# A change to a kernel

A Trainium2 kernel in Tile for eight cores. Each change is traced through the code before it is run; then its result is given, and at the end why.

## The inputs

From the reference program:

~~~python
kernel_name = 'mk_decoder_postln_d1_seqx_r8_d5aff5'
~~~

The reference program's inputs, by name, type and shape, before any split over the cores:

~~~text
x: bfloat16 [64, 64, 256]
ctx_2048: bfloat16 [64, 64, 256]
mask_1xSxS2_ff0: bfloat16 [1, 64, 64]
L0_attn_qkv: bfloat16 [256, 768]
L0_attn_o_proj: bfloat16 [256, 256]
L0_attn_gamma: bfloat16 [256]
L0_attn_beta: bfloat16 [256]
L0_xattn_Wq: bfloat16 [256, 2048]
L0_xattn_bq: bfloat16 [2048]
L0_xattn_Wk: bfloat16 [256, 512]
L0_xattn_bk: bfloat16 [512]
L0_xattn_Wv: bfloat16 [256, 512]
L0_xattn_bv: bfloat16 [512]
L0_xattn_Wo: bfloat16 [2048, 256]
L0_xattn_qn_w: bfloat16 [128]
L0_xattn_kn_w: bfloat16 [128]
L0_ffn_gate_w: bfloat16 [64, 256]
L0_ffn_gu_w: bfloat16 [64, 128, 256]
L0_ffn_dp_w: bfloat16 [64, 256, 64]
L0_ffn_sh_gate_w: bfloat16 [64, 256]
L0_ffn_sh_up_w: bfloat16 [64, 256]
L0_ffn_sh_down_w: bfloat16 [256, 64]
L0_ffn_sh_gate1_w: bfloat16 [1, 256]
~~~

## The kernel

This version passes the check below.

~~~python
import math
from contextlib import ExitStack
import concourse.bass as bass
from concourse import mybir
from concourse.kernels.custom_comms.mesh import tile_mesh_allgather_device
F32 = mybir.dt.float32
BF = mybir.dt.bfloat16
I32 = mybir.dt.int32
ALU = mybir.AluOpType
AF = mybir.ActivationFunctionType
AX = mybir.AxisListType
GROUPS = [list(range(8))]
SH = ("core_a", "core_b", "hbm")
NT = 4
def input_shard_spec():
    return {
        "x": (SH, None, None),
        "ctx_2048": (SH, None, None),
        "L0_ffn_gu_w": (None, SH, None),
        "L0_ffn_dp_w": (None, SH, None),
    }
def interleave(*gens):
    gens = list(gens)
    while gens:
        for g in list(gens):
            if next(g, "end") == "end":
                gens.remove(g)
def lock(*gens, skew=0):
    live = dict(enumerate(gens))
    step = 0
    while live:
        w = 0
        for t in list(live):
            if step >= t * skew:
                r = next(live[t], "end")
                if r == "end":
                    del live[t]
                else:
                    w += r or 0
        step += 1
        yield w
def chain(*gens):
    for g in gens:
        yield from g
def run(main, *fillers):
    for _ in main:
        for g, n in fillers:
            for _ in range(n):
                next(g, None)
def kernel(tc, ins, outs):
    nc = tc.nc
    out = outs[0]
    V, S, G, T = nc.vector, nc.scalar, nc.gpsimd, nc.tensor
    with ExitStack() as st:
        sb = st.enter_context(tc.sbuf_pool(name="const", bufs=1))
        wk = st.enter_context(tc.sbuf_pool(name="work", bufs=2))
        w4 = st.enter_context(tc.sbuf_pool(name="work4", bufs=4))
        w1 = st.enter_context(tc.sbuf_pool(name="work1", bufs=1))
        wb = st.enter_context(tc.sbuf_pool(name="big", bufs=6))
        wa = st.enter_context(tc.sbuf_pool(name="big2", bufs=2))
        wm = st.enter_context(tc.sbuf_pool(name="mid", bufs=5))
        psT = st.enter_context(tc.psum_pool(name="psT", bufs=1))
        psA = st.enter_context(tc.psum_pool(name="psA", bufs=3))
        psG = st.enter_context(tc.psum_pool(name="psG", bufs=3))
        psO = st.enter_context(tc.psum_pool(name="psO", bufs=1))
        S.preload_act_table_set("natural_log_exp_and_others")
        tpb = psT.tile([128, 2, 512], BF, name="tpb")
        tpn = [0]
        def tp_tile(shape):
            tpn[0] += 1
            n = math.prod(shape[1:])
            ap = tpb[0:shape[0], tpn[0] % 2, 0:n]
            return ap.rearrange("p (a b) -> p a b", a=shape[1]) if len(shape) == 3 else ap
        def load(name, shape, src, eng=None, dt=BF):
            t = sb.tile(shape, dt, name=name)
            (eng or nc.sync).dma_start(out=t[:], in_=src)
            return t
        xf = ins["x"].rearrange("b s h -> (b s) h")
        x_sb = load("x_sb", [128, NT, 256], xf.rearrange("(t p) h -> p t h", p=128))
        rows = sb.tile([6, 128], BF, name="rows")
        S.dma_start(out=rows[0:2, :], in_=ins["L0_attn_gamma"].rearrange("(k p) -> k p", p=128))
        S.dma_start(out=rows[2:4, :], in_=ins["L0_attn_beta"].rearrange("(k p) -> k p", p=128))
        qkv = load("qkv", [128, 2, 768], ins["L0_attn_qkv"].rearrange("(k p) n -> p k n", p=128))
        ctx = load("ctx", [128, NT, 256], ins["ctx_2048"].rearrange("b s h -> (b s) h").rearrange("(t p) h -> p t h", p=128))
        rows2 = sb.tile([4, 128], BF, name="rows2")
        S.dma_start(out=rows2[0:1, :], in_=ins["L0_xattn_qn_w"][:].unsqueeze(0))
        S.dma_start(out=rows2[1:2, :], in_=ins["L0_xattn_kn_w"][:].unsqueeze(0))
        S.dma_start(out=rows2[2:4, :], in_=ins["L0_ffn_sh_gate1_w"].rearrange("o (k p) -> (o k) p", p=128))
        Wk = load("Wk", [128, 2, 512], ins["L0_xattn_Wk"].rearrange("(k p) n -> p k n", p=128))
        brow = sb.tile([128, 3072], BF, name="brow")
        V.memset(brow[:], 0.0)
        G.dma_start(out=brow[0:1, 2048:2560], in_=ins["L0_xattn_bk"][:].unsqueeze(0))
        G.dma_start(out=brow[0:1, 2560:3072], in_=ins["L0_xattn_bv"][:].unsqueeze(0))
        G.dma_start(out=brow[0:1, 0:2048], in_=ins["L0_xattn_bq"][:].unsqueeze(0))
        msk = sb.tile([128, 64], BF, name="msk")
        for i in range(2):
            G.dma_start(out=msk[i * 64:(i + 1) * 64, :], in_=ins["mask_1xSxS2_ff0"][0])
        Wv = load("Wv", [128, 2, 512], ins["L0_xattn_Wv"].rearrange("(k p) n -> p k n", p=128))
        wo1 = load("wo1", [128, 2, 256], ins["L0_attn_o_proj"].rearrange("(k p) n -> p k n", p=128))
        gun = w1.tile([128, 8, 256], BF, name="gun")
        dpn = w1.tile([128, 32, 64], BF, name="dpn")
        gv = ins["L0_ffn_gu_w"].rearrange("e (q j) h -> j e q h", j=2)
        for j in range(2):
            nc.sync.dma_start(out=gun[j * 64:(j + 1) * 64, :, :], in_=gv[j])
        Wq = w1.tile([128, 2, 2048], BF, name="Wq", tag="wqe")
        nc.sync.dma_start(out=Wq[:], in_=ins["L0_xattn_Wq"].rearrange("(k p) n -> p k n", p=128))
        for j in range(2):
            nc.sync.dma_start(out=dpn[j * 64:(j + 1) * 64, :, :], in_=ins["L0_ffn_dp_w"][:, :, :])
        Wo = load("Wo", [128, 16, 256], ins["L0_xattn_Wo"].rearrange("(k p) n -> p k n", p=128))
        gwn = load("gwn", [64, 256], ins["L0_ffn_gate_w"][:, :])
        shn = sb.tile([128, 256], BF, name="shn")
        nc.sync.dma_start(out=shn[0:64, :], in_=ins["L0_ffn_sh_gate_w"][:, :])
        nc.sync.dma_start(out=shn[64:128, :], in_=ins["L0_ffn_sh_up_w"][:, :])
        shd = load("shd", [128, 2, 64], ins["L0_ffn_sh_down_w"].rearrange("(k p) i -> p k i", k=2))
        ident = sb.tile([128, 128], BF, name="ident")
        G.memset(ident[:], 0.0)
        G.affine_select(out=ident[:], in_=ident[:], compare_op=ALU.not_equal, fill=1.0, base=0,
                        pattern=[[-1, 128]], channel_multiplier=1)
        cm = sb.tile([128, 128], F32, name="cm")
        G.memset(cm[:], 0.0)
        G.affine_select(out=cm[:], in_=cm[:], compare_op=ALU.is_ge, fill=-1e30, base=0,
                        pattern=[[-1, 128]], channel_multiplier=1)
        G.affine_select(out=cm[:, 0:64], in_=cm[:, 0:64], compare_op=ALU.is_ge, fill=-1e30, base=63,
                        pattern=[[0, 64]], channel_multiplier=-1)
        ones = sb.tile([128, 1], BF, name="ones")
        V.memset(ones[:], 1.0)
        orow = sb.tile([128, 128], BF, name="orow")
        V.memset(orow[:], 1.0)
        e5 = sb.tile([128, 1], F32, name="e5")
        V.memset(e5[:], 1e-5)
        e6 = sb.tile([128, 1], F32, name="e6")
        V.memset(e6[:], 1e-6)
        mhalf = sb.tile([128, 4], F32, name="mhalf")
        V.memset(mhalf[:], -0.5)
        grp = {"kind": None, "prev": [], "cur": []}
        def act(kind, *a, **kw):
            i = S.activation(*a, **kw).ins
            if kind != grp["kind"]:
                grp["kind"], grp["prev"], grp["cur"] = kind, grp["cur"], []
            grp["cur"].append(i)
            for p in grp["prev"]:
                tc.add_manual_dep(i, p.name, mybir.DependencyInfo(mybir.DependencyClass.NoSync,
                                                                  mybir.DependencyReason.DATA), reason="act table group")
        def rstd_of(dst, var, eps, scale=1.0):
            act("E", dst, var, AF.Ln, bias=eps[:], scale=scale)
            act("E", dst, dst, AF.Exp, scale=-0.5)
        def pow_rstd(x, n, sfx=""):
            rs = w4.tile([128, n], F32, name=f"pw{n}{sfx}")
            G.tensor_tensor(out=rs[:], in0=x, in1=mhalf[:, 0:n], op=ALU.pow)
            return rs
        def ln_stats(y, table=False, sfx=""):
            stt = w4.tile([128, 6], F32, name="bnst" + sfx)
            V.bn_stats(out=stt[:], in_=y)
            mv = w4.tile([128, 2], F32, name="bnmv" + sfx)
            V.bn_aggr(out=mv[:], in_=stt[:])
            if not table:
                V.tensor_scalar(out=mv[:, 1:2], in0=mv[:, 1:2], scalar1=1e-5, scalar2=None, op0=ALU.add)
                return mv, pow_rstd(mv[:, 1:2], 1, sfx)
            rs = w4.tile([128, 1], F32, name="bnrs" + sfx)
            rstd_of(rs[:], mv[:, 1:2], e5)
            return mv, rs
        def ln_apply(eng, dst, y, mv, rs):
            eng.tensor_scalar(out=dst, in0=y, scalar1=mv[:, 0:1], scalar2=rs[:], op0=ALU.subtract, op1=ALU.mult)
        tpp = tp_tile([128, 6])
        T.transpose(tpp[:], rows[:], ident[0:6, 0:6])
        prA = sb.tile([128, 6], F32, name="prA")
        V.tensor_copy(out=prA[:, 0:4], in_=tpp[:, 0:4])
        gam = [prA[:, k:k + 1] for k in range(2)]
        bet = [prA[:, 2 + k:3 + k] for k in range(2)]
        xnT = sb.tile([128, 2, 512], BF, name="xnT")
        x2x = w1.tile([128, NT, 256], BF, name="x2x")
        qk1 = w1.tile([128, 4, 512], BF, name="qk1")
        v1 = sb.tile([128, NT, 256], BF, name="v1")
        def ring(t, kind, shape, dt):
            if t >= 2:
                return psG.tile(shape, dt, name="gu", tag="gu")
            return tp_tile(shape) if kind == "tp" else psA.tile(shape, dt, name=kind, tag=kind)
        def self_pre(t):
            xn = wk.tile([128, 256], BF, name="xn")
            mv, rs = ln_stats(x_sb[:, t, :], t < 2, "f" if t > 1 else "")
            ln_apply(V, xn[:], x_sb[:, t, :], mv, rs)
            G.tensor_tensor(out=x2x[:, t, :], in0=x_sb[:, t, :], in1=x_sb[:, t, :], op=ALU.add)
            yield
            tp = ring(t, "tp", [128, 2, 128], BF)
            for k in range(2):
                T.transpose(tp[:, k, :], xn[:, k * 128:(k + 1) * 128], ident[:])
            for k in range(2):
                V.tensor_scalar(out=xnT[:, k, t * 128:(t + 1) * 128], in0=tp[:, k, :], scalar1=gam[k],
                                scalar2=bet[k], op0=ALU.mult, op1=ALU.add)
            yield
        def self_proj(P):
            cs = slice(P * 256, P * 256 + 256)
            for m in range(2):
                ps = ring(2 * P, "mm", [128, 2, 256], F32)
                for n in range(2):
                    for k in range(2):
                        T.matmul(ps[:, n, :], lhsT=qkv[:, k, (m * 2 + n) * 128:(m * 2 + n + 1) * 128],
                                 rhs=xnT[:, k, cs], start=k == 0, stop=k == 1)
                S.copy(qk1[:, 2 * m:2 * m + 2, cs], ps[:])
            yield
            ps = ring(2 * P, "mm", [128, 2, 256], F32)
            for u in range(2):
                t = P * 2 + u
                for k in range(2):
                    T.matmul(ps[:, u, :], lhsT=xnT[:, k, t * 128:(t + 1) * 128],
                             rhs=qkv[:, k, 512:768], start=k == 0, stop=k == 1)
            S.copy(v1[:, P * 2:P * 2 + 2, :], ps[:])
            yield
        x1f = sb.tile([128, NT, 256], F32, name="x1f")
        x1 = sb.tile([128, NT, 256], BF, name="x1")
        x2 = x1f
        x2T = sb.tile([128, 2, 512], BF, name="x2T")
        WT = sb.tile([128, 512], BF, name="WT")
        sg = sb.tile([128, NT], F32, name="sg")
        def self_tile(t):
            ts = slice(t * 128, (t + 1) * 128)
            sps = ring(t, "mm", [128, 128], F32)
            for k in range(2):
                T.matmul(sps[:], lhsT=qk1[:, k, ts], rhs=qk1[:, 2 + k, ts], start=k == 0, stop=k == 1)
            ssb = wk.tile([128, 128], F32, name="ssb")
            V.scalar_tensor_tensor(out=ssb[:], in0=sps[:], scalar=1.0 / 16, in1=cm[:], op0=ALU.mult, op1=ALU.add)
            mx = w4.tile([128, 1], F32, name="mx1")
            V.tensor_reduce(out=mx[:], in_=ssb[:], axis=AX.X, op=ALU.max, negate=True)
            yield
            p1 = wk.tile([128, 128], BF, name="p1")
            sm = w4.tile([128, 1], F32, name="sm1")
            act("E", p1[:], ssb[:], AF.Exp, bias=mx[:], accum_out=sm[:])
            V.reciprocal(out=sm[:], in_=sm[:])
            tp = ring(t, "tp", [128, 128], BF)
            T.transpose(tp[:], p1[:], ident[:])
            pT = wk.tile([128, 128], BF, name="pT1")
            V.tensor_copy(out=pT[:], in_=tp[:])
            yield
            aps = ring(t, "mm", [128, 2, 128], F32)
            for k in range(2):
                T.matmul(aps[:, k, :], lhsT=v1[:, t, k * 128:(k + 1) * 128], rhs=pT[:], start=True, stop=True)
            aT = wk.tile([128, 2, 128], BF, name="aT1")
            S.copy(aT[:], aps[:])
            yield
            ops = ring(t, "mm", [128, 256], F32)
            for k in range(2):
                T.matmul(ops[:], lhsT=aT[:, k, :], rhs=wo1[:, k, :], start=k == 0, stop=k == 1)
            y = wk.tile([128, 256], F32, name="yf")
            V.scalar_tensor_tensor(out=y[:], in0=ops[:], scalar=sm[:], in1=x2x[:, t, :], op0=ALU.mult, op1=ALU.add)
            mv, rs = ln_stats(y[:], t < 2, "f" if t > 1 else "")
            ln_apply(V, x1[:, t, :], y[:], mv, rs)
            ln_apply(V, x1f[:, t, :], y[:], mv, rs)
            yield
        tpp = tp_tile([128, 4])
        T.transpose(tpp[:], rows2[:], ident[0:4, 0:4])
        prB = sb.tile([128, 4], F32, name="prB")
        V.tensor_copy(out=prB[:], in_=tpp[:])
        wqk = sb.tile([128, 1], F32, name="wqk")
        V.tensor_tensor(out=wqk[:], in0=prB[:, 0:1], in1=prB[:, 1:2], op=ALU.mult)
        guT = sb.tile([128, 8, 2048], BF, name="guT")
        dpT = sb.tile([128, 8, 1024], BF, name="dpT")
        def expert_weights():
            gul = w1.tile([128, 2, 8, 128], BF, name="gul")
            for k in range(2):
                for h in range(2):
                    tp = psO.tile([128, 4, 128], BF, name="mo", tag="mo")
                    for q in range(4):
                        T.transpose(tp[:, q, :], gun[:, h * 4 + q, k * 128:(k + 1) * 128], ident[:])
                    S.copy(gul[:, k, h * 4:h * 4 + 4], tp[:])
                    yield
            tile_mesh_allgather_device(tc, guT[:], gul[:].rearrange("p k q e -> p (k q e)"), "R p f -> S p R f",
                                       replica_groups=GROUPS)
            dpl = w1.tile([128, 32, 32], BF, name="dpl")
            for j in range(2):
                js = slice(j * 64, (j + 1) * 64)
                G.tensor_copy(out=dpl[js], in_=dpn[js].rearrange("p h (q j) -> p j q h", j=2)[:, j])
            tile_mesh_allgather_device(tc, dpT[:], dpl[:].rearrange("p q h -> p (q h)"), "R p f -> S p R f",
                                       replica_groups=GROUPS)
            yield
        guv = guT[:].rearrange("p r (k q e) -> p r k q e", k=2, q=8)
        dpv = dpT[:].rearrange("p r (q h) -> p q r h", q=32)
        ctxT = sb.tile([128, 2, 512], BF, name="ctxT")
        kT = sb.tile([128, 4, 512], BF, name="kT")
        v2 = sb.tile([128, NT, 512], BF, name="v2")
        def kv_tile(t):
            ts = slice(t * 128, (t + 1) * 128)
            tp = psG.tile([128, 2, 128], BF, name="gu", tag="gu")
            for k in range(2):
                T.transpose(tp[:, k, :], ctx[:, t, k * 128:(k + 1) * 128], ident[:])
            V.tensor_copy(out=ctxT[:, :, ts], in_=tp[:])
            yield
            ps = psG.tile([128, 4, 128], F32, name="gu", tag="gu")
            psf = ps[:].rearrange("p k d -> p (k d)")
            T.matmul(psf, lhsT=orow[:], rhs=brow[:, 2048:2560], start=True, stop=False)
            for k in range(2):
                T.matmul(psf, lhsT=ctxT[:, k, ts], rhs=Wk[:, k, :], start=False, stop=k == 1)
            ksq = wk.tile([128, 4, 128], BF, name="ksq")
            S.activation(ksq[:], ps[:], AF.Square)
            kss = w4.tile([128, 4], F32, name="kss")
            V.tensor_reduce(out=kss[:], in_=ksq[:], axis=AX.X, op=ALU.add)
            V.tensor_scalar(out=kss[:], in0=kss[:], scalar1=128e-6, scalar2=None, op0=ALU.add)
            kss = pow_rstd(kss[:], 4)
            kn = wk.tile([128, 4, 128], BF, name="kn")
            V.tensor_tensor(out=kn[:], in0=ps[:], in1=kss[:].unsqueeze(2).to_broadcast([128, 4, 128]), op=ALU.mult)
            yield
            tp = psG.tile([128, 4, 128], BF, name="gu", tag="gu")
            for k in range(4):
                T.transpose(tp[:, k, :], kn[:, k, :], ident[:])
            S.activation(kT[:, :, ts], tp[:], AF.Copy, scale=wqk[:])
            ps = psG.tile([128, 512], F32, name="gu", tag="gu")
            T.matmul(ps[:], lhsT=orow[:], rhs=brow[:, 2560:3072], start=True, stop=False)
            for k in range(2):
                T.matmul(ps[:], lhsT=ctxT[:, k, ts], rhs=Wv[:, k, :], start=False, stop=k == 1)
            S.copy(v2[:, t, :], ps[:])
            yield
        gwT = sb.tile([128, 2, 65], BF, name="gwT")
        shT = sb.tile([128, 2, 128], BF, name="shT")
        sdT = sb.tile([64, 2, 128], BF, name="sdT")
        def small_weights():
            tp = psO.tile([128, 2, 64], BF, name="mo", tag="mo")
            for k in range(2):
                T.transpose(tp[:, k, :], gwn[:, k * 128:(k + 1) * 128], ident[0:64, 0:64])
            V.tensor_copy(out=gwT[:, :, 0:64], in_=tp[:])
            V.tensor_copy(out=gwT[:, :, 64], in_=prB[:, 2:4])
            tp = psO.tile([128, 2, 128], BF, name="mo", tag="mo")
            for k in range(2):
                T.transpose(tp[:, k, :], shn[:, k * 128:(k + 1) * 128], ident[:])
            V.tensor_copy(out=shT[:], in_=tp[:])
            sps = psO.tile([64, 2, 128], BF, name="mo", tag="mo")
            for k in range(2):
                T.transpose(sps[:, k, :], shd[:, k, :], ident[:])
            V.tensor_copy(out=sdT[:], in_=sps[:])
            yield
        def cross_tile(t):
            def early(shape):
                return (psA if t < 2 else psG).tile(shape, F32, name="mm", tag="mm" if t < 2 else "gu")
            tp = tp_tile([128, 2, 128]) if t < 2 else psG.tile([128, 2, 128], BF, name="gu", tag="gu")
            for k in range(2):
                T.transpose(tp[:, k, :], x1[:, t, k * 128:(k + 1) * 128], ident[:])
            x1T = wk.tile([128, 2, 128], BF, name="x1T")
            V.tensor_copy(out=x1T[:], in_=tp[:])
            yield 0.5
            qT = wb.tile([128, 2, 16, 64], BF, name="qT", tag="b")
            sq = wb.tile([128, 2, 16, 64], BF, name="sq", tag="b")
            for g in range(4):
                ps = early([128, 4, 128])
                for h in range(4):
                    hh = slice((g * 4 + h) * 128, (g * 4 + h + 1) * 128)
                    T.matmul(ps[:, h, :], lhsT=brow[:, hh], rhs=orow[:], start=True, stop=False)
                    for k in range(2):
                        T.matmul(ps[:, h, :], lhsT=Wq[:, k, hh], rhs=x1T[:, k, :], start=False, stop=k == 1)
                qs = qT[:, :, g * 4:(g + 1) * 4, :]
                S.copy(qs.rearrange("p b h s -> p h b s"), ps[:].rearrange("p h (b s) -> p h b s", b=2))
                (V if g else G).tensor_tensor(out=sq[:, :, g * 4:(g + 1) * 4, :], in0=qs, in1=qs, op=ALU.mult)
                if g % 2:
                    yield 1.0
            ss = early([128, 8, 2])
            for j in range(8):
                for b in range(2):
                    T.matmul(ss[:, j, b:b + 1], lhsT=sq[:, b, 2 * j:2 * j + 2, :].rearrange("p h s -> p (h s)"),
                             rhs=ones[:], start=True, stop=True)
            rq = w4.tile([128, 16], F32, name="rq")
            rstd_of(rq[:], ss[:].rearrange("p j b -> p (j b)"), e6, 1.0 / 128)
            yield 1.0
            s2 = wb.tile([128, 16, 64], F32, name="s2", tag="b")
            for hf in range(2):
                ps = psA.tile([128, 8, 64], F32, name="mm", tag="mm")
                for jj in range(4):
                    j = hf * 4 + jj
                    for b in range(2):
                        T.matmul(ps[:, jj * 2 + b, :],
                                 lhsT=qT[:, b, 2 * j:2 * j + 2, :].rearrange("p h s -> p (h s)"),
                                 rhs=kT[:, j // 2, t * 128 + b * 64:t * 128 + b * 64 + 64], start=True, stop=True)
                h8 = slice(hf * 8, hf * 8 + 8)
                V.tensor_tensor(out=s2[:, h8, :], in0=ps[:],
                                in1=rq[:, h8].unsqueeze(2).to_broadcast([128, 8, 64]), op=ALU.mult)
                G.tensor_tensor(out=s2[:, h8, :], in0=s2[:, h8, :],
                                in1=msk[:].unsqueeze(1).to_broadcast([128, 8, 64]), op=ALU.add)
                yield 1.0
            mx = w4.tile([128, 16], F32, name="mx2")
            p = wm.tile([128, 16, 64], BF, name="p2", tag="m")
            sm = w4.tile([128, 16], F32, name="sm2")
            pT = wm.tile([128, 8, 128], BF, name="pT2", tag="m")
            for hf in range(2):
                h8 = slice(hf * 8, hf * 8 + 8)
                V.tensor_reduce(out=mx[:, h8], in_=s2[:, h8, :], axis=AX.X, op=ALU.max, negate=t < 2 and hf == 1)
                if t > 1 or hf == 0:
                    V.tensor_tensor(out=s2[:, h8, :], in0=s2[:, h8, :],
                                    in1=mx[:, h8].unsqueeze(2).to_broadcast([128, 8, 64]), op=ALU.subtract)
                yield 1.5
            act("E", p[:, 0:8, :], s2[:, 0:8, :], AF.Exp)
            if t > 1:
                act("E", p[:, 8:16, :], s2[:, 8:16, :], AF.Exp)
            else:
                for i in range(8, 16):
                    act("E", p[:, i, :], s2[:, i, :], AF.Exp, bias=mx[:, i:i + 1])
            yield 0.0
            for hf in range(2):
                h8 = slice(hf * 8, hf * 8 + 8)
                V.tensor_reduce(out=sm[:, h8], in_=p[:, h8, :], axis=AX.X, op=ALU.add)
                V.reciprocal(out=sm[:, h8], in_=sm[:, h8])
                G.tensor_tensor(out=p[:, h8, :], in0=p[:, h8, :],
                                in1=sm[:, h8].unsqueeze(2).to_broadcast([128, 8, 64]), op=ALU.mult)
            yield 1.5
            for hf in range(2):
                tp = tp_tile([128, 4, 128])
                for jj in range(4):
                    j = hf * 4 + jj
                    T.transpose(tp[:, jj, :], p[:, 2 * j:2 * j + 2, :].rearrange("p b e -> p (b e)"), ident[:])
                S.copy(pT[:, hf * 4:hf * 4 + 4, :], tp[:])
            yield 1.0
            aT = wa.tile([128, 16, 128], BF, name="aT2", tag="a")
            for kp in range(2):
                pss = [psA.tile([128, 2, 256], F32, name="mm", tag="mm") for b in range(2)]
                for kk in range(2):
                    kv = kp * 2 + kk
                    for b in range(2):
                        T.matmul(pss[b][:, kk, :], lhsT=v2[b * 64:b * 64 + 64, t, kv * 128:(kv + 1) * 128],
                                 rhs=pT[b * 64:b * 64 + 64, 2 * kv:2 * kv + 2, :].rearrange("p j c -> p (j c)"),
                                 start=True, stop=True)
                for b in range(2):
                    o = aT[:, kp * 8:kp * 8 + 8, b * 64:b * 64 + 64]
                    i = pss[b][:].rearrange("p k (h s) -> p (k h) s", s=64)
                    S.copy(o, i)
            yield 1.0
            ops = psA.tile([128, 256], F32, name="mm", tag="mm")
            for h in range(16):
                T.matmul(ops[:], lhsT=aT[:, h, :], rhs=Wo[:, h, :], start=h == 0, stop=h == 15)
            y = wk.tile([128, 256], F32, name="y")
            V.tensor_tensor(out=y[:], in0=ops[:], in1=x1f[:, t, :], op=ALU.add)
            mv, rs = ln_stats(y[:])
            x2b = wk.tile([128, 256], BF, name="x2b")
            ln_apply(V, x2b[:], y[:], mv, rs)
            ln_apply(V, x2[:, t, :], y[:], mv, rs)
            yield 1.5
            ts = slice(t * 128, (t + 1) * 128)
            tp = tp_tile([128, 2, 128])
            for k in range(2):
                T.transpose(tp[:, k, :], x2b[:, k * 128:(k + 1) * 128], ident[:])
            V.tensor_copy(out=x2T[:, :, ts], in_=tp[:])
            lps = psA.tile([128, 65], F32, name="mm", tag="mm")
            for k in range(2):
                T.matmul(lps[:], lhsT=x2T[:, k, ts], rhs=gwT[:, k, :], start=k == 0, stop=k == 1)
            lg = wk.tile([128, 65], F32, name="lg")
            V.tensor_copy(out=lg[:], in_=lps[:])
            yield 0.5
            m8 = w4.tile([128, 8], F32, name="m8")
            V.max(out=m8[:], in_=lg[:, 0:64])
            zap = wk.tile([128, 64], F32, name="zap")
            V.match_replace(out=zap[:], in_to_replace=m8[:], in_values=lg[:, 0:64], imm_value=-1e30)
            V.tensor_tensor(out=zap[:], in0=zap[:], in1=lg[:, 0:64], op=ALU.not_equal)
            nm = w4.tile([128, 1], F32, name="nm")
            de = wk.tile([128, 64], F32, name="de")
            sgt = sg[:, t:t + 1]
            if t < 2:
                V.tensor_scalar(out=nm[:], in0=m8[:, 0:1], scalar1=-1.0, scalar2=None, op0=ALU.mult)
                act("E", de[:], lg[:, 0:64], AF.Exp, bias=nm[:])
                V.tensor_scalar(out=sgt, in0=lg[:, 64:65], scalar1=-80.0, scalar2=None, op0=ALU.max)
                act("E", sgt, sgt, AF.Exp, scale=-1.0)
                V.tensor_scalar(out=sgt, in0=sgt, scalar1=1.0, scalar2=None, op0=ALU.add)
                V.reciprocal(out=sgt, in_=sgt)
            else:
                V.tensor_scalar(out=nm[:], in0=m8[:, 0:1], scalar1=-0.5, scalar2=None, op0=ALU.mult)
                th = wk.tile([128, 65], F32, name="ee")
                act("S", th[:, 0:64], lg[:, 0:64], AF.Tanh, bias=nm[:], scale=0.5)
                act("S", th[:, 64:65], lg[:, 64:65], AF.Tanh, scale=0.5)
                V.tensor_scalar(out=sgt, in0=th[:, 64:65], scalar1=0.5, scalar2=0.5, op0=ALU.mult, op1=ALU.add)
                V.tensor_scalar(out=de[:], in0=th[:, 0:64], scalar1=-1.0, scalar2=1.0, op0=ALU.mult, op1=ALU.add)
                V.reciprocal(out=de[:], in_=de[:])
                V.scalar_tensor_tensor(out=de[:], in0=th[:, 0:64], scalar=1.0, in1=de[:], op0=ALU.add, op1=ALU.mult)
            V.tensor_tensor(out=de[:], in0=de[:], in1=zap[:], op=ALU.mult)
            s8 = w4.tile([128, 1], F32, name="s8")
            V.tensor_reduce(out=s8[:], in_=de[:], axis=AX.X, op=ALU.add)
            V.reciprocal(out=s8[:], in_=s8[:])
            w = wk.tile([128, 2, 64], BF, name="w")
            V.tensor_scalar(out=w[:], in0=de[:].unsqueeze(1).to_broadcast([128, 2, 64]), scalar1=s8[:],
                            scalar2=None, op0=ALU.mult)
            yield 1.0
            tp = tp_tile([128, 128])
            T.transpose(tp[:], w[:].rearrange("p j e -> p (j e)"), ident[:])
            V.tensor_copy(out=WT[:, ts], in_=tp[:])
            yield 0.5
        outv = out.rearrange("b s h -> (b s) h").rearrange("(r t p) h -> p r t h", r=8, t=NT)
        def moe(t0, nt):
            hs = slice(t0 * 128, (t0 + nt) * 128)
            N = nt * 128
            nq = 2 // nt
            st = {}
            def gu_tile(n, shape=(128, 2, 256)):
                if t0 and n % 5 > 1:
                    return psA.tile(list(shape), F32, name="gu", tag="mm")
                return psG.tile(list(shape), F32, name="gu", tag="gu")
            def shared():
                gus = gu_tile(0, (64, 2, N))
                for g in range(2):
                    for k in range(2):
                        T.matmul(gus[:, g, :], lhsT=shT[:, k, g * 64:(g + 1) * 64], rhs=x2T[:, k, hs],
                                 start=k == 0, stop=k == 1)
                ssl = wk.tile([64, N], BF, name="ssl")
                act("S", ssl[:], gus[:, 0, :], AF.Silu)
                sit = wk.tile([64, N], BF, name="sit")
                V.tensor_tensor(out=sit[:], in0=gus[:, 1, :], in1=ssl[:], op=ALU.mult)
                st["ysh"] = ysh = w1.tile([128, nt, 256], F32, name=f"ysh{t0}")
                ps = gu_tile(1, (128, nt, 256))
                for u in range(nt):
                    T.matmul(ps[:, u, :], lhsT=sit[:, u * 128:(u + 1) * 128], rhs=sdT[:].rearrange("p k h -> p (k h)"),
                             start=True, stop=True)
                for u in range(nt):
                    V.scalar_tensor_tensor(out=ysh[:, u, :], in0=ps[:, u, :], scalar=sg[:, t0 + u:t0 + u + 1],
                                           in1=x2[:, t0 + u, :], op0=ALU.mult, op1=ALU.add)
                yield
            def experts():
                st["ops"] = ops = psO.tile([128, nt, 8, 32], F32, name="mo", tag="mo")
                for n in range(32 // nq):
                    gu = gu_tile(n, (128, 2, nq, N))
                    for j in range(nq):
                        q = n * nq + j
                        for g in range(2):
                            for k in range(2):
                                T.matmul(gu[:, g, j, :], lhsT=guv[:, g * 4 + q // 8, k, q % 8, :], rhs=x2T[:, k, hs],
                                         start=k == 0, stop=k == 1)
                    sl = w4.tile([128, nq, N], BF, name="sl")
                    act("S", sl[:], gu[:, 0], AF.Silu)
                    sw = w4.tile([128, nq, N], BF, name="sw")
                    (V if t0 or n % 4 == 3 else G).tensor_tensor(out=sw[:], in0=sl[:], op=ALU.mult,
                                                            in1=WT[:, hs].unsqueeze(1).to_broadcast([128, nq, N]))
                    it = w4.tile([128, nq, N], BF, name="it")
                    V.tensor_tensor(out=it[:], in0=gu[:, 1], in1=sw[:], op=ALU.mult)
                    for j in range(nq):
                        q = n * nq + j
                        for u in range(nt):
                            T.matmul(ops[:, u], lhsT=it[:, j, u * 128:(u + 1) * 128], rhs=dpv[:, q],
                                     start=q == 0 and u == 0, stop=q == 31, skip_group_check=True)
                    yield
            def end():
                ops, ysh = st["ops"], st["ysh"]
                ob = w1.tile([128, nt, 256], BF, name=f"ob{t0}")
                for u in range(nt):
                    y = wk.tile([128, 256], F32, name="y")
                    V.tensor_tensor(out=y[:], in0=ops[:, u].rearrange("p r h -> p (r h)"), in1=ysh[:, u, :], op=ALU.add)
                    mv, rs = ln_stats(y[:])
                    ln_apply(V, ob[:, u, :], y[:], mv, rs)
                for u in range(nt):
                    every = (wa if t0 < 2 else wb).tile([128, 8, 256], BF, name="every", tag="a" if t0 < 2 else "b")
                    tile_mesh_allgather_device(tc, every[:], ob[:, u, :], "R p f -> S p R f", replica_groups=GROUPS)
                    nc.sync.dma_start(out=outv[:, :, t0 + u, :], in_=every[:])
                yield
            return shared(), experts(), end()
        pairs = [(0, 1), (2, 3)]
        def front(P):
            a, b = pairs[P]
            yield from lock(self_pre(a), self_pre(b))
            yield from self_proj(P)
            yield from lock(self_tile(a), self_tile(b))
        def kvs(P):
            a, b = pairs[P]
            yield from lock(kv_tile(a), kv_tile(b))
        def trace(g, n=None):
            while n is None or n > 0:
                if next(g, "end") == "end":
                    return
                n = n - 1 if n else n
        run(front(0), (kvs(0), 1))
        trace(expert_weights())
        trace(small_weights())
        c0 = lock(cross_tile(0), cross_tile(1), skew=1)
        c1 = lock(cross_tile(2), cross_tile(3), skew=1)
        fill = chain(kvs(1), front(1))
        for _ in range(7):
            next(c0)
            trace(fill, 2)
        trace(fill)
        shA, moA, endA = moe(0, 2)
        shB, moB, endB = moe(2, 1)
        shC, moC, endC = moe(3, 1)
        m0 = chain(shA, moA)
        trace(c0)
        trace(c1, 5)
        for _ in range(3):
            trace(m0, 4)
            trace(c1, 1)
        trace(c1, 2)
        for _ in c1:
            trace(m0, 3)
        trace(m0)
        trace(shB)
        trace(moB, 2)
        trace(endA)
        trace(moB)
        trace(shC)
        trace(moC, 2)
        trace(endB)
        trace(moC)
        trace(endC)
~~~

## The check

Each version is built for the chip and then run in the instruction-level simulator with its race detector on. The run must end, and the outputs must be finite and agree with the reference within bounds. A version can fail by a data race, a semaphore race, a deadlock, NaN or inf, wrong values, a read of memory that it has not written, or a refusal by the build. The simulator fills memory that was never written with NaN and refuses most reads of bytes that still belong to an earlier tile. Tile gives a tile its slot at its first write; tiles of one tag take their slots in the order in which the code first writes them, while other ready work may be reordered; a deadlock over slots is found when the kernel is built.

## Change 1, to the kernel above

~~~diff
--- before.py
+++ after.py
@@ -555,25 +555,26 @@
                 if next(g, "end") == "end":
                     return
                 n = n - 1 if n else n
-        run(front(0), (kvs(0), 1))
-        trace(expert_weights())
-        trace(small_weights())
+        run(front(0), (front(1), 1))
+        fill = chain(kvs(0), kvs(1))
         c0 = lock(cross_tile(0), cross_tile(1), skew=1)
         c1 = lock(cross_tile(2), cross_tile(3), skew=1)
-        fill = chain(kvs(1), front(1))
-        for _ in range(7):
+        for _ in range(6):
             next(c0)
-            trace(fill, 2)
-        trace(fill)
+            trace(fill, 1)
+        late = chain(expert_weights(), small_weights())
+        trace(late)
         shA, moA, endA = moe(0, 2)
         shB, moB, endB = moe(2, 1)
         shC, moC, endC = moe(3, 1)
         m0 = chain(shA, moA)
+        trace(c0, 3)
+        trace(c1, 2)
+        trace(c0, 2)
+        trace(c1, 3)
+        trace(c0, 2)
+        trace(c1, 3)
         trace(c0)
-        trace(c1, 5)
-        for _ in range(3):
-            trace(m0, 4)
-            trace(c1, 1)
         trace(c1, 2)
         for _ in c1:
             trace(m0, 3)
~~~

### Trace

1. The diff, in order.
 - `run(front(0), (kvs(0), 1))` becomes `run(front(0), (front(1), 1))`. `front(1)` is now interleaved with `front(0)`, touching the shared `wk` tags `xn`, `ssb`, `p1`, `pT1`, `aT1`, `yf`, with PSUM tags `mm` for tiles 0-1 and `gu` for tiles 2-3.
 - `trace(expert_weights())` and `trace(small_weights())` move below the first c0 loop as `late`. They touch tag `mo`, `guT`, `dpT`, `gwT`, `shT`, `sdT`.
 - `fill` becomes `chain(kvs(0), kvs(1))`. These write `ctxT`, `kT`, `v2` and use tag `gu`.
 - The loop shrinks from 7 trips with `trace(fill, 2)` to 6 trips with `trace(fill, 1)`, and `trace(fill)` is gone.
 - c0 and c1 are interleaved: c0 3, c1 2, c0 2, c1 3, c0 2, c1 3, then the rest of c0. The old `trace(m0, 4)` interleave is gone.

2. Does `front(1)` finish inside `run`? `self_pre` yields twice. `lock` yields once more on the step where both generators end, since `yield w` follows the deletions, so the pair gives 3. `self_proj` gives 2. `self_tile` yields 4 times, so its lock gives 5. `front(0)` therefore makes 10 trips, and `front(1)` receives 10 nexts and needs 10. Its last real work falls on the 9th. `x1` and `x1f` for tiles 2 and 3 are written before any c1 code.

3. Can the shared `wk` tags deadlock? On trip 1 the code writes `xn` for tiles 0 and 1, then tiles 2 and 3, and only on trip 2 reads tiles 0 and 1. Four tiles are open in code order on 2 slots. The third write waits for the release of tile 0, which needs only the transposes of `xn` 0 into `tpb` through `ring(0, "tp", ...)`. Those need no slot of tag `xn`, and nothing of tile 0 depends on tile 2, so the scheduler may run them first.

 The same shape holds for `ssb` (read by the Exp one stage later) and for `aT1` (read by the o_proj matmul one stage later). In each tag the code order is tiles 0, 1, 2, 3, and tiles 0-1 take their PSUM from `psA` and `tpb` while tiles 2-3 take `gu`. No edge runs from tile 0 back to tile 2, so no cycle of slots is found.

4. What does c0 need from `fill`, and when? `kv_tile` yields 3 times, so each `kvs` lock yields 4 times: three real stages and one empty ending step. `kT` and `v2` are written only in the third stage, by `S.activation(kT[:, :, ts], tp[:], AF.Copy, scale=wqk[:])` and `S.copy(v2[:, t, :], ps[:])`.

 `cross_tile` stages counted from 0: x1T; two q groups; two more; `ss`; then `s2` half 0 at stage 4, which reads `kT[:, j // 2, t * 128 + b * 64:...]`. Trip 5 of the loop runs tile 0 at stage 4. By then `fill` has had 4 nexts, so `kvs(0)` has finished and `kT` columns 0:256 are written. Tile 1 reaches stage 4 on trip 6. Both reads follow their writes.

5. Where does `fill` stand after the loop?
 - Trip 1: `kvs(0)` stage 1.
 - Trip 2: `kvs(0)` stage 2.
 - Trip 3: `kvs(0)` stage 3, writing `kT` 0:256 and `v2` tiles 0-1.
 - Trip 4: the empty ending yield of `kvs(0)`.
 - Trip 5: `kvs(1)` stage 1, writing `ctxT` columns 256:512.
 - Trip 6: `kvs(1)` stage 2, writing `kn` for tiles 2 and 3.

 `kvs(1)` stage 3 needs a seventh next. Does a later line supply it? `late` contains only `expert_weights()` and `small_weights()`. All following lines trace `late`, `c0`, `c1`, `m0`, `shB`, `moB`, `endA`, `shC`, `moC`, `endB`, `endC`. None names `fill`, and a generator that is not advanced emits nothing. The writes of `kT[:, :, 256:512]` and `v2[:, 2:4, :]` are never emitted.

6. Who reads those bytes? After `trace(c1, 2)`, c1 has run steps 0 and 1. The next `trace(c1, 3)` runs steps 2, 3 and 4, and step 4 is tile 2 at stage 4: the matmul with `rhs=kT[:, j // 2, 256 + b * 64 : ...]`. Tile 3 follows at step 5 with columns 384:512. Later `lhsT=v2[b * 64:b * 64 + 64, t, ...]` reads `v2` for t = 2 and 3. `kT` and `v2` come from `sb` with one buffer, have no `memset`, and no other writer. Their second halves are thus read never written, whatever the schedule. Unwritten memory holds NaN, which would pass through `s2` into the softmax, but the read comes first.

7. Do the moved weights still precede their readers? `gwT` is read at cross stage 13; c0 has reached only stage 5 when `late` runs to the end, so `small_weights` is in place. `guT`, `dpT`, `shT` and `sdT` are read only by `m0` and later. The single `mo` slot is used stage by stage in `late` and then by `ops` of `moe`, in code order.

8. Does the c0/c1 interleave overfill tag `b` (6 slots)? At the first `trace(c1, 2)`, c0 has only the `s2` of tile 1 open, and c1 adds `qT` and `sq` of tile 2. After the next two pieces c1 holds at most `qT`, `sq`, `s2` of tile 2 and `qT`, `sq` of tile 3: five. Tag `m` (5) sees `p2` of tile 2 only at c1 step 8, after c0's four `m` tiles have had their last reads. Tag `a` (2) is likewise past c0. The count fits.

9. Does the activation grouping form a cycle? `act("S")` first comes at tile 2's Tanh, after all c0 code and after tile 3's Exp, so its edges point only backward in code order.

10. Weighing: no slot cycle, space growth or illegal operand was found. The certain fault is the dropped end of `fill`: `kvs(1)` stops one stage short, and the scores matmul of tile 2 reads `kT` columns 256 and up, which nothing has written. NaN in the output would be only its consequence. The forecast is a failure by a read of memory that was never written.

Verdict before the run: it reads memory that it has not written, or goes out of bounds (chance of passing: 3 in 100).

### Result

The version read memory that it had not written, or went out of bounds.

~~~text
concourse.bass_interp.WorkerFailure: Worker process crashed during simulation: 1 (exit code 1), 2 (exit code 1), 3 (exit code 1), 4 (exit code 1), 5 (exit code 1), 6 (exit code 1), 7 (exit code 1), 8 (exit code 1)
Worker 1 raised RuntimeError: Attempt to read data for sbuf tensor kT_216 (id: 45) accessed memory that's uninitialized
(The other workers' errors are in this exception's `raised`, and on stderr.)
~~~

## Trying a fix

Steps 5 and 6 found this fault. The message's `kT_216` (id: 45), named by worker 1, is the `kT` tile whose columns 256 to 511 stay unwritten because the loop of 6 trips leaves `fill` one stage short. All eight workers crashed. Draining `fill` after the loop supplies `kT` and `v2` before c1.

~~~diff
--- before.py
+++ after.py
@@ -563,4 +563,5 @@
             next(c0)
             trace(fill, 1)
+        trace(fill)
         late = chain(expert_weights(), small_weights())
         trace(late)
~~~

The drain emits stage 3 of `kv_tile` for tiles 2 and 3, so both halves of `kT` and `v2` are written before c1 starts. It adds no tile beyond those the original kernel had; its `gu` tiles are each consumed in their own stage. Tag `b` peaks within 6 slots, and the last Exp of c1 at step 9 precedes the first Silu of `m0`. A hidden slot or collective fault remains the main risk. Chance of passing: 88 in 100.

The patched version passed the check.

The pass confirms that the missing stage was the only fault this check stops on; the patched version was not run on a chip. The patch cures the fault by emitting real writes. It restores one removed line, `trace(fill)`, and gives up no part of the new c0/c1 interleave. By the code, the drain could also stand just before the first `trace(c1, 3)`, ahead of c1 step 4.

## Why change 1 failed

The deciding rule comes from the code: a generator that is not advanced emits nothing. Before the change, seven trips of `trace(fill, 2)` gave 14 advances, all that `chain(kvs(1), front(1))` takes (4 and 10), so the removed drain had nothing left to emit. By the code a chip would be harmed too (not run): scores and values of tiles 2 and 3 would come from whatever those SBUF bytes held.

The trace in hindsight. The forecast was right, by the real cause. Steps 5 and 6 decided it.

Step 9 is false where it says "first comes at tile 2's Tanh". The first is the `AF.Silu` of `shared()`: the first `trace(m0, 3)` runs after c1 step 10, while tile 2's Tanh sits in stage 14, thus step 14. Tile 3's last Exp, at step 9, still precedes both, so that step's conclusion stands.

The patched version keeps the changed interleave, so the doubts over slots in steps 3 and 8 are settled for the build and simulator.

To carry over. When a change reorders generators that emit a kernel in slices, count each one's yields, including the empty ending step of `lock`, against the advances given. Check that these advances, or a drain such as `trace(fill)`, emit each stage before the first reader of what it writes.
